# A change to a kernel

A Trainium2 kernel in raw Bass. Each change is traced through the code before it is run; then its result is given, and at the end why.

## The inputs

From the reference program:

~~~python
kernel_name = 'mk_vit_tower_d1_tok_img1024_r4_7b8331'
~~~

The reference program's inputs, by name, type and shape:

~~~text
x: float32 [8, 512, 256, 4]
L0_tok_weight: float32 [256, 4]
L0_tok_weighted_sum: float32 [256, 256]
L0_attn_qkv_w: float32 [768, 256]
L0_attn_qkv_b: float32 [768]
L0_attn_out_w: float32 [256, 256]
L0_attn_out_b: float32 [256]
L0_ffn_Wg: float32 [256, 8]
L0_ffn_bg: float32 [8]
L0_ffn_W1: float32 [8, 256, 1024]
L0_ffn_b1: float32 [8, 1024]
L0_ffn_W2: float32 [8, 1024, 256]
L0_ffn_b2: float32 [8, 256]
~~~

## The kernel

This version passes the check below. Parts that the changes do not touch are left out, as marked.

~~~python
from contextlib import ExitStack
import concourse.bass as bass
from concourse import mybir
F32 = mybir.dt.float32
F32R = mybir.dt.float32r
F16 = mybir.dt.float16
I32 = mybir.dt.int32
ALU = mybir.AluOpType
ACT = mybir.ActivationFunctionType
AX = mybir.AxisListType
P = 128
BATCHES = 8
TOKENS = 512
TT = TOKENS // P
D = 256
DK = D // P
TAPS = 4
XK = D * TAPS // P
HEADS = 16
HD = D // HEADS
GROUPS = HEADS // 4
QKV = 3 * D
EXPERTS = 8
HIDDEN = 1024
HM = HIDDEN // P
CHUNKS = EXPERTS * HM
LAG = 3
HBUFS = 4
UNITS = GROUPS * TT
LN_EPS = 1e-5
NORM_EPS = 1e-12
SCORE_SCALE = HD ** -0.5
ONE_BITS = 127 << 23
EXPONENT = 0x7F800000
RSQRT_GUESS = 0x5F1FFFF9
FIRST_STEP = 0.703952253
FIRST_GAP = 2.38924456
THIRD = 0.375
TOP = 2.0 ** 14
FLOOR = 2.0 ** -40
def attention_order(alone=False, first_ffn=False):
# ... lines 42 to 44 left out
    mix, unit = (FIRST_MIX, [u - 0.6 * sooner for u in UNIT]) if first_ffn else (LATER_MIX, LATER_UNIT)
# ... lines 46 to 50 left out
    steps += [(mix[TT - 1] + 0.5, "ln1", 0), (norm, "qk_norm", 0), (20.0 if later else 24.0, "out_bias", 0)]
    if alone:
        early = ["mix_weights 0", "split_half 0", "mix_weights 1", "split_half 1", "split 1", "split 2",
                 "projections 0", "mix 0", "split 3", "mix 1", "ln1_half 0", "mix 2", "mix 3", "ln1_turn 0", "ln1_turn 1",
                 "ln1_half 1", "qkv 0", "rotate 0", "ln1_turn 2", "qkv 1", "rotate 1", "ln1_turn 3", "qkv 2",
                 "rotate 2", "qkv 3", "rotate 3", "qk_norm 0", "unit 0", "unit 1", "stack 0", "unit 2", "stack 1",
                 "key_turn 0", "key_copy 0", "unit 3", "stack 2", "key_turn 1", "key_copy 1", "stack 3", "key_turn 2",
                 "key_copy 2", "key_turn 3", "key_copy 3", "projections 1"]
        steps = [(0.1 * k, name.split()[0], int(name.split()[1])) for k, name in enumerate(early)]
        steps.append((30.0, "out_bias", 0))
    first, pace, behind = (LATER_FIRST, LATER_PACE, 1.5) if later else (25.6, PACE, 0)
# ... lines 62 to 85 left out
PACE = 0.66
LATER_MIX = [None, None, 0.6, 2.1]
LATER_TURN, LATER_GAP, LATER_NORM = 4.6, 1.45, 11.0
LATER_UNIT = [12.8, 14.1, 15.4, 16.7]
LATER_FIRST, LATER_PACE = 20.2, 0.82
FIRST_MIX = [3.6, 4.3, 5.2, 6.3]
FIRST_ATT = [0.0, 1.7, 2.5, 3.4]
UNIT = [18.55, 19.4, 20.2, 21.0]
PIECES = 4
def bodies():
# ... lines 96 to 99 left out
        at = {2: (None, -7.5, -3.55, -3.5, 0.2, 0.9, 3.2, 3.9),
              3: (-3.8, -1.85, 0.2, 4.5, 4.7, 5.3, 5.9, 6.5),
              6: (0.6, 2.0, 3.2, 3.5, 4.3, 5.0, 5.7, 6.4)}.get(e, (0.6, 2.0, 3.7, 3.9, 4.4, 5.0, 5.7, 6.4))
# ... lines 103 to 120 left out
            while waiting and waiting[0][0] < c + 1:
                order.append(waiting.pop(0)[1:])
        return order
    between = {("scores", 0): [("v_max", 0), ("maxima", 0), ("maxima", 1), ("reduce", 0), ("scales", 0),
                               ("parts", 0), ("parts", 1), ("parts", 2), ("parts", 3)],
               ("scores", 12): [("maxima", 2), ("maxima", 3), ("reduce", 1), ("scales", 1), ("parts", 4), ("parts", 5)],
               ("scores", 20): [("parts", 6), ("parts", 7)], ("scores", 28): [("maxima", 4)],
               ("scores", 10): [("stack_b2", 0)],
               ("split_ahead", 0): [("f1", 0), ("f1", 1), ("f1", 2)],
               ("gates_turn", 0): [("f1", 3)]}
# ... lines 131 to 134 left out
def exps_first(order):
    order = list(order)
    for passed, step in (("parts", ("scores",)), ("f1", ("scores", "gates"))):
        for k in range(len(order) - 1):
            if order[k][0] == passed and order[k + 1][0] in step:
                order[k], order[k + 1] = order[k + 1], order[k]
    return order
class Signal:
    def __init__(self, sem, per_batch):
        self.sem, self.per_batch = sem, per_batch
    def at(self, batch, count):
        return batch * self.per_batch + count
def wait(eng, signal, batch, count):
    value = signal.at(batch, count)
    if not (isinstance(value, int) and value <= 0):
        eng.wait_ge(signal.sem, value)
class Chain:
    def __init__(self, sem):
        self.sem, self.count = sem, 0
    def link(self, eng, ins):
        ins.then_inc(self.sem, 1)
        self.count += 1
        eng.wait_ge(self.sem, self.count)
def build(nc, x_t, mix_w, mix_sum_t, qkv_w_t, qkv_b, out_w_t, out_b, gate_w, gate_b, w1, b1_t, w2, b2,
          rope_cos, rope_sin, unit, out):
    first_order, second_order, merged, last_order = bodies()
    w1_parts = nc.dram_tensor("w1_parts", [EXPERTS, P, 2, DK, HIDDEN], F16, kind="Internal").ap()
    w2_parts = nc.dram_tensor("w2_parts", [EXPERTS, P, 2, HM, D], F16, kind="Internal").ap()
    with ExitStack() as ctx:
        def sb(name, shape, dt=F32):
            return ctx.enter_context(nc.sbuf_tensor(name, shape, dt))
        def bank(name):
            return ctx.enter_context(nc.psum_tensor(name, [P, 512], F32))
        def two_banks(name):
            return ctx.enter_context(nc.psum_tensor(name, [P, 2, 512], F32))
        def sem(name):
            return ctx.enter_context(nc.semaphore(name))
        def signal(name, per_batch):
            return Signal(sem(name), per_batch)
        ident = sb("ident", [P, P])
        mix = sb("mix", [P, 2, XK, D], F32R)
        qkvw = sb("qkvw", [P, 2, DK, QKV], F32R)
        outw = sb("outw", [P, 2, DK, D], F32R)
        qkvb = sb("qkvb", [P, QKV])
# ... lines 179 to 193 left out
        resid = sb("resid", [P, TT, D])
        normed = sb("normed", [P, TT, D])
        turned_h = sb("turned_h", [P, 2, DK, P], F32R)
        turned_l = sb("turned_l", [P, 2, DK, P], F32R)
        qk = sb("qk", [P, TT, 2 * D])
        tmp_a = sb("tmp_a", [P, 2 * D])
        tmp_b = sb("tmp_b", [P, 2 * D])
        stack = sb("stack", [P, 2, HEADS, 4, HD], F16)
        qt = sb("qt", [P, HEADS // 2, TOKENS], F16)
        kt = sb("kt", [P, HEADS // 2, TOKENS], F16)
        v16 = sb("v16", [P, 2, TT, HEADS, 2, HD], F16)
        v32 = v16[:].rearrange("p a t h s d -> p (a t h s d)").bitcast(F32)\
# ... lines 206 to 223 left out
        squares = [probs[0][:, t, :] for t in range(TT)]
# ... lines 225 to 228 left out
        mean = sb("mean", [P, TT])
# ... lines 230 to 232 left out
        y1 = sb("y1", [P, TT * 2 * HEADS])
# ... lines 234 to 241 left out
        wg3 = sb("wg3", [P, TT, 3, EXPERTS], F32R)
        turned_gates = sb("turned_gates", [P, TOKENS], F32R)
# ... lines 244 to 249 left out
        hl = [sb(f"hl{i}", [P, TOKENS], F16) for i in range(HBUFS)]
# ... lines 251 to 253 left out
        pow2 = sb("pow2", [P, 2])
        inv2 = sb("inv2", [P, 2])
        scl = sb("scl", [P, 2])
        vmx = sb("vmx", [P, DK])
        vmxr = sb("vmxr", [P, DK])
        vbound = sb("vbound", [P, 2])
        vscl = sb("vscl", [P, 2])
        both_s = two_banks("bank_s")
        bank_s = [both_s[:, i, :] for i in range(2)]
        bank_m = bank("bank_m")
        bank_o = bank("bank_o")
        both_h = two_banks("bank_h")
        bank_h = [both_h[:, i, :] for i in range(2)]
        bank_f = [bank(f"bank_f{i}") for i in range(2)]
        turn_ps = bank_m[:, :].rearrange("p (k t) -> p k t", t=P)
        tile_ps = [b[:, 0:DK * P].rearrange("p (k t) -> p k t", t=P) for b in (bank_m, bank_o)]
        consts_in = sem("consts_in")
        pool_consts = sem("pool_consts")
        rope_in = sem("rope_in")
        rope_apart = sem("rope_apart")
        qk_apart = sem("qk_apart")
        b2_in = sem("b2_in")
# ... lines 276 to 279 left out
        v_max = sem("v_max")
# ... lines 281 to 286 left out
        maxima = sem("maxima")
        maxima_all = sem("maxima_all")
        maxima_summed = sem("maxima_summed")
        scales = sem("scales")
# ... lines 291 to 302 left out
        resid_out = signal("resid_out", TT)
        ln1_out = signal("ln1_out", TT)
# ... lines 305 to 309 left out
        qkv_out = signal("qkv_out", TT)
        v_out = signal("v_out", TT)
        v_biased = sem("v_biased")
        squared = signal("squared", TT)
        summed = signal("summed", TT)
        qk_unit = signal("qk_unit", TT)
        stack_hi = signal("stack_hi", 2 * TT)
        stack_ready = signal("stack_ready", 2 * TT)
        keys_turned = sem("keys_turned")
        stack_turned = [signal(f"stack_turned{a}", 16 * TT) for a in range(2)]
        scored = signal("scored", 4 * UNITS)
        exped = signal("exped", 2 * UNITS)
        halved = signal("halved", 2 * UNITS)
# ... lines 323 to 342 left out
        att_v = Chain(sem("att_v"))
# ... lines 344 to 353 left out
        def sums_bank(e):
            return (bank_o if e == EXPERTS - 1 else bank_m)[:, 0:3]
        def x_rows(b, t):
            return spare_w1[:, t - 2] if b == 0 and t >= 2 else xraw[t % 2]
        def x_parts(b, t, half):
            return odd_x[half] if b == 0 and t % 2 else (xh[:, half_x[half]], xl[:, half_x[half]])
        def x_landed(eng, b, t):
            if b == 0 and t >= 2:
                eng.wait_ge(x_first[t - 2], 16)
            else:
                wait(eng, x_in[t % 2], b, 16 * (t // 2 + 1) - (16 if b else 0))
        def x_free(eng, b, t, half):
            back = 2 if b == 0 else 1
            if t >= back or b:
                wait(eng, x_used, b, 2 * (t - back) + half + 1)
        def score_banks(n, alone):
            return both_h if alone and n % 2 else both_s
        def qkv_banks(t, alone):
            return bank_h if alone and t % 2 else bank_s
        def key_bank(t):
            return bank_f[t % 2][:, :].bitcast(F16).rearrange("p (h t) -> p h t", t=P)
        def stack_of(b, t):
            if t < 2:
                return stacks[t]
            return more_stacks[:, t - 2] if b == 0 else spare_stacks[t - 2]
        def stack_slots(b, t, a):
            stack_t = stack_of(b, t)
            high, low = ((stack_t[:, 0, :, 0:4:2, :], stack_t[:, 0, :, 1:4:2, :]) if a == 0 else
                         (stack_t[:, 1, :, 0:2, :], stack_t[:, 1, :, 2:4, :]))
            values = units_at[:, t % 2, a * D:(a + 1) * D].rearrange("p (h d) -> p h d", d=HD)
            return high, low, values.unsqueeze(2).broadcast_to([P, HEADS, 2, HD])
        def piece(p, part):
            half, quarter = divmod(p % PIECES, PIECES // 2)
            w = (w2s if half else w1s)[p // PIECES % 2]
            cut = slice(1024 * quarter, 1024 * (quarter + 1))
            return (w[:, part].rearrange("p k n -> p (k n)")[:, cut],
                    raw[:, 2048 * half:2048 * (half + 1)][:, cut], scl[:, half:half + 1])
        def run(eng, steps):
            def ordered(steps_):
                return exps_first(steps_) if eng is nc.scalar else steps_
            for stage, n in ordered(first_order):
                steps(stage, n, 0 if stage == "f1" else None, 0)
            for stage, n in ordered(second_order):
                steps(stage, n, 0, 1)
            for i in range(1, BATCHES - 1):
                for stage, n in ordered(merged):
                    steps(stage, n, i, i + 1)
            for stage, n in last_order:
                steps(stage, n, BATCHES - 1, None)
        taps = raw[:, 0:TAPS * D].rearrange("p (t o) -> p t o", t=TAPS)
        sums = raw[:, TAPS * D:(TAPS + DK) * D].rearrange("p (k o) -> p k o", k=DK)
# ... lines 405 to 414 left out
        def split_pairs(eng, out_ap, in_ap):
            return eng.tensor_copy(out_ap.rearrange("p (h s f) -> p h s f", s=2, f=HD // 2),
                                   in_ap.rearrange("p (h f s) -> p h s f", s=2, f=HD // 2))
        def make_mix(eng, half):
            rows = made.rearrange("p (k o) -> p k o", o=D)
            eng.wait_ge(mix_in[0], 32)
            if half:
                eng.wait_ge(mix_in[1], 16)
            for k in range(XK)[half_x[half]]:
                ins = eng.tensor_tensor(rows[:, k, :], sums[:, k % DK, :], taps[:, k // DK, :], ALU.mult)
            ins.then_inc(mix_made[half], 1)
        @block.sync
        def _(sp):
            def load_x(b, tiles):
                for t in tiles:
                    if b:
                        wait(sp, x_lo, b, 2 * (t - 1))
                        wait(sp, x_hi, b, 2 * (t - 1))
                    sp.dma_start(x_rows(b, t)[:], x_t[b * TT + t])\
                        .then_inc(x_first[t - 2] if b == 0 and t >= 2 else x_in[t % 2].sem, 16)
# ... lines 435 to 454 left out
            def load_raw_w1(e):
                if e:
                    sp.wait_ge(parts_lo, PIECES * (e - 1) + PIECES // 2)
                else:
                    sp.wait_ge(set_lo, 2)
                sp.dma_start(raw[:, 0:2048].rearrange("p (k n) -> p k n", k=DK),
                             w1[e].rearrange("(k p) n -> p k n", p=P)).then_inc(raw_in[0], 16)
            def load_raw_w2(e):
                if e:
                    sp.wait_ge(parts_lo, PIECES * e)
                sp.dma_start(raw[:, 2048:4096].rearrange("p (k n) -> p k n", k=HM),
                             w2[e].rearrange("(k p) n -> p k n", p=P)).then_inc(raw_in[1], 16)
            def load_raw(e):
                load_raw_w1(e)
                load_raw_w2(e)
            def store_parts(e):
                sp.wait_ge(parts_hi, PIECES * (e + 1))
                sp.wait_ge(parts_lo, PIECES * (e + 1))
                sp.dma_start(w1_parts[e], w1s[e % 2][:]).then_inc(parts_out[e % 2], 16)
                sp.dma_start(w2_parts[e], w2s[e % 2][:]).then_inc(parts_out[e % 2], 16)
            def load_expert(b, e):
                s = e % 2
                wait(sp, z_ready, b, HM * (e - 1))
                sp.dma_start(w1s[s][:], w1_parts[e]).then_inc(w1_in[s].sem, 16)
                wait(sp, f2_done, b, HM * (e - 1))
                sp.dma_start(w2s[s][:], w2_parts[e]).then_inc(w2_in[s].sem, 16)
            def turn_stacks(b, tiles):
                for t in tiles:
                    for a in range(2 if b else 1):
                        wait(sp, stack_ready, b, 2 * t + a + 1)
                        if t == 0:
                            wait(sp, scored, b, 0)
                        else:
                            wait(sp, stack_turned[a], b, 16 * t)
                        sp.dma_start_transpose((qt, kt)[a][:, :, t * P:(t + 1) * P],
                                               stack_of(b, t)[:, a].rearrange("p h s d -> p (h s d)"))\
                          .then_inc(stack_turned[a].sem, 16)
            def store(b):
                for half in range(2):
                    tiles = slice(TT // 2 * half, TT // 2 * (half + 1))
                    wait(sp, acc_done, b, EXPERTS * TT - TT // 2 * (1 - half))
                    sp.dma_start(out[b].rearrange("(t p) d -> p t d", p=P)[:, tiles], accs[b % 2][:, tiles])\
                      .then_inc(stored.sem, 16)
            load_raw_w2(0)
            load_raw_w1(0)
            load_x(1, [0, 1])
            turn_stacks(0, range(TT))
            load_raw(1)
            store_parts(0)
            load_raw(2)
# ... lines 505 to 539 left out
        def _(pool):
            def steps(stage, n, fb, ab):
                if stage == "f1" and fb == 0:
                    wait(pool, h_hi, fb, 2 * (n + 1))
                    wait(pool, f2_done, fb, n - HBUFS + 1)
                    pool.tensor_tensor(hl[n % HBUFS][:], h32[n % 2][:], hh[n % HBUFS][:], ALU.subtract)\
                        .then_inc(h_lo.sem, 1)
                elif stage == "projections" and n == 1:
                    for t in range(TT):
                        wait(pool, v_out, ab, t + 1)
                        pool.tensor_tensor(v32[:, t, :, 0, :], v32[:, t, :, 0, :],
                                           qkvb[:, 2 * D:QKV].rearrange("p (h d) -> p h d", d=HD), ALU.add)\
                            .then_inc(v_biased, 1)
                elif stage == "v_scaled":
                    wait(pool, weighed, 1, UNITS)
                    pool.wait_ge(maxima_summed, EXPERTS - 2)
                    pool.memset(v16[:, 0, :, :, 1, :], 1.0)
                    pool.memset(v16[:, 1, :, :, 1, :], 0.0).then_inc(v_filled, 1)
                elif stage == "v_max":
                    pool.wait_ge(v_max, 1)
                    pool.partition_all_reduce(vmxr[:], vmx[:], P, bass.bass_isa.ReduceOp.max).then_inc(v_max_all, 1)
                elif stage == "reduce":
                    pool.wait_ge(maxima, 3 * (n + 1))
                    if n:
                        pool.wait_ge(scales, n)
                    pool.partition_all_reduce(mxr[:], mx[:], P, bass.bass_isa.ReduceOp.max).then_inc(maxima_all, 1)
                elif stage == "out_bias":
                    wait(pool, ln1_out, ab, TT)
                    if fb is None:
                        wait(pool, scored, ab, 2)
                    pool.tensor_tensor(resid[:], resid[:], outb[:].unsqueeze(1).broadcast_to([P, TT, D]),
                                       ALU.add).then_inc(resid_biased.sem, 1)
            pool.memset(v32[:, :, :, 1, :], 1.0).then_inc(pool_consts, 1)
            pool.wait_ge(proj_in[0], 16)
            for k in range(DK):
                ins = split_pairs(pool, qk[:, k, :], apart[:, k, 0:2 * D])
            ins.then_inc(qk_apart, 1)
            pool.wait_ge(rope_in, 16 * 3)
            split_pairs(pool, qkvb[:, 0:2 * D], raw_bias)
            for dst, src in ((cos, raw_cos), (sin, raw_sin)):
                ins = split_pairs(pool, dst[:].rearrange("p t d -> p (t d)"), src)
            ins.then_inc(rope_apart, 1)
            pool.wait_ge(consts_in, 16 * 6)
            pool.tensor_copy(hl[0][:, 0:P], ident[:]).then_inc(pool_consts, 1)
            run(pool, steps)
        @block.scalar
        def _(act):
            def copy(out_ap, in_ap):
                return act.activation(out_ap, in_ap, ACT.Copy)
            def split_x(b, t, halves):
                x_landed(act, b, t)
                for half in halves:
                    x_free(act, b, t, half)
                    copy(x_parts(b, t, half)[0], x_rows(b, t)[:, half_x[half]]).then_inc(x_hi.sem, 1)
            def steps(stage, n, fb, ab):
# ... lines 595 to 604 left out
                elif stage == "projections":
                    act.wait_ge(proj_in[n], 16)
                    if n == 0:
                        copy(qkvw[:, 0, :, 2 * D:QKV], apart[:, :, 2 * D:QKV])
                        act.wait_ge(qk_apart, 1)
                        copy(qkvw[:, 0, :, 0:2 * D], qk[:, 0:DK, :]).then_inc(set_hi, 1)
                    else:
                        copy(outw[:, 0].rearrange("p k n -> p (k n)"), raw_out).then_inc(set_hi, 1)
                elif stage == "mix" and fb is None:
                    wait(act, x_used, ab, 2 * (n + 1))
                    copy(resid[:, n, :], bank_s[n % 2][:, 0:D]).then_inc(resid_out.sem, 1)
                elif stage == "qkv" and fb is None:
                    wait(act, qkv_done, ab, n + 1)
                    if n == 0:
                        act.wait_ge(pool_consts, 1)
                    copy(v32[:, n, :, 0, :],
                         qkv_banks(n, True)[1][:, 0:D].rearrange("p (h d) -> p h d", d=HD)).then_inc(v_out.sem, 1)
                elif stage == "ln1_turn":
                    wait(act, ln1_turned, ab, n + 1)
                    if n >= 2:
                        wait(act, qkv_done, ab, n - 1)
                    wait(act, projected, ab, 0)
                    copy(turned_h[:, n % 2], tile_ps[n % 2]).then_inc(ln1_hi.sem, 1)
                elif stage == "rotate":
                    wait(act, qkv_out, ab, n + 1)
                    wait(act, weighed, ab, 0)
                    act.activation(squares[n], qk[:, n, :], ACT.Square).then_inc(squared.sem, 1)
                elif stage == "stack":
                    wait(act, qk_unit, ab, n + 1)
                    for a in range(2):
                        wait(act, weighed, ab, 0)
                        high, _, unit_qk = stack_slots(ab, n, a)
                        copy(high, unit_qk).then_inc(stack_hi.sem, 1)
                elif stage == "key_copy":
                    act.wait_ge(keys_turned, n + 1)
                    copy(kt[:, :, n * P:(n + 1) * P], key_bank(n)).then_inc(stack_turned[1].sem, 16)
                elif stage == "scores":
                    u, half = divmod(n, 2)
                    if ab < 2:
                        terms = probs[u % 2][:, 2 * half:2 * half + 2, :]
# ... lines 645 to 701 left out
        def _(pe):
            def parts(out_ap, high, low, w, lo_w, start=True, stop=True):
                n = len(high)
                for k in range(n):
                    pe.matmul(out_ap, high[k], w[k], start=start and k == 0, stop=False, skip_group_check=True)
                    pe.matmul(out_ap, high[k], lo_w[k], start=False, stop=False, skip_group_check=True)
                    last = pe.matmul(out_ap, low[k], w[k], start=False, stop=stop and k == n - 1,
                                     skip_group_check=True)
                return last
            def turn(signal_, t, source):
                for k in range(DK):
                    last = pe.transpose(tile_ps[t % 2][:, k, :], source(k), ident[:])
                last.then_inc(signal_.sem, 1)
            def steps(stage, n, fb, ab):
                if stage == "mix_ahead":
                    if ab + 1 < BATCHES:
                        steps("mix", n, fb, ab + 1)
                elif stage == "mix":
                    wait(pe, mixed_out, ab, n - 1)
                    wait(pe, resid_out, ab, n - 1)
                    if ab > 1 and n < 2:
                        wait(pe, h2_out, ab, 0)
                    elif ab == 1 and n < 2 or ab > 1:
                        wait(pe, accn_ready, ab, 0)
                    for half in range(2):
# ... lines 727 to 732 left out
                        last = parts(bank_s[n % 2][:, 0:D], [high[:, k % (XK // 2), :] for k in ks], [low[:, k % (XK // 2), :] for k in ks],
                                     [mix[:, 0, k, :] for k in ks], [mix[:, 1, k, :] for k in ks],
                                     start=half == 0, stop=half == 1)
                        last.then_inc(x_used.sem, 1)
                elif stage == "ln1_turn":
                    wait(pe, ln1_out, ab, n + 1)
                    if n >= 2:
                        wait(pe, ln1_lo, ab, n - 1)
                    elif n == 1:
                        wait(pe, ln2_wide, ab, 0)
                    else:
                        wait(pe, gt_out, ab, 0)
                        if ab == 1:
                            pe.wait_ge(scales, 3)
                    if n == 0 and fb is None:
                        pe.wait_ge(consts_in, 16 * 6)
                    turn(ln1_turned, n, lambda k: normed[:, n, k * P:(k + 1) * P])
                elif stage == "qkv":
# ... lines 751 to 757 left out
                    elif fb is not None:
                        wait(pe, qkv_out, ab, n)
                        wait(pe, v_out, ab, n)
                    at_qk, at_v = qkv_banks(n, fb is None)
# ... lines 762 to 765 left out
                    high = [turned_h[:, n % 2, k, :] for k in range(DK)]
                    low = [turned_l[:, n % 2, k, :] for k in range(DK)]
                    parts(at_qk[:, :], high, low, [qkvw[:, 0, k, 0:2 * D] for k in range(DK)],
                          [qkvw[:, 1, k, 0:2 * D] for k in range(DK)])
                    last = parts(at_v[:, 0:D], high, low, [qkvw[:, 0, k, 2 * D:QKV] for k in range(DK)],
                                 [qkvw[:, 1, k, 2 * D:QKV] for k in range(DK)])
                    last.then_inc(qkv_done.sem, 1)
                elif stage == "key_turn":
                    if n == 0:
                        pe.wait_ge(pool_consts, 2)
                    else:
                        wait(pe, stack_turned[1], ab, 16 * (n - 1))
                    wait(pe, stack_ready, ab, 2 * n + 2)
                    for h in range(HEADS // 2):
                        last = pe.transpose(key_bank(n)[:, h, :],
                                            stack_of(ab, n)[:, 1, 2 * h:2 * h + 2].rearrange("p h s d -> p (h s d)"),
                                            hl[0][:, 0:P])
                    last.then_inc(keys_turned, 1)
                elif stage == "scores":
                    (g, tile), half = divmod(n // 2, TT), n % 2
                    if n == 0:
                        for turned in stack_turned:
                            wait(pe, turned, ab, 16 * TT)
                        wait(pe, qkv_out, ab, TT)
                        wait(pe, v_out, ab, TT)
                    wait(pe, exped, ab, n - (1 if fb is None else 0))
                    for j in range(2):
                        h = 4 * g + 2 * half + j
                        lo = 64 * j
                        pe.matmul(score_banks(n, fb is None)[:, j, :], kt[lo:lo + 64, h // 2, tile * P:(tile + 1) * P],
                                  qt[lo:lo + 64, h // 2, :], start=True, stop=True).then_inc(scored.sem, 1)
                elif stage == "weigh":
                    g, tile = divmod(n, TT)
# ... lines 799 to 842 left out
                elif stage == "project":
# ... lines 844 to 849 left out
                    last = parts(bank_s[n % 2][:, 0:D], [turned_h[:, n % 2, k, :] for k in range(DK)],
                                 [turned_l[:, n % 2, k, :] for k in range(DK)], [outw[:, 0, k, :] for k in range(DK)],
                                 [outw[:, 1, k, :] for k in range(DK)])
                    last.then_inc(projected.sem, 1)
                elif stage == "ln2_turn":
                    wait(pe, ln2_out, ab, n + 1)
                    wait(pe, att_lo, ab, TT)
                    if n >= 2:
# ... lines 858 to 937 left out
        def _(dve):
# ... lines 939 to 951 left out
            def norm_scale(tiles, of):
                st, g, m, v = of[:, tiles], gap[:, tiles], mean[:, tiles], var[:, tiles]
                dve.tensor_tensor(g, st[:, :, 0, 1], st[:, :, 1, 1], ALU.subtract)
                dve.tensor_tensor(m, st[:, :, 0, 1], st[:, :, 1, 1], ALU.add)
                att_v.link(dve, dve.tensor_tensor(v, st[:, :, 0, 2], st[:, :, 1, 2], ALU.add))
                dve.tensor_scalar(m, m, 0.5, None, ALU.mult)
                dve.tensor_scalar(v, v, 1.0 / D, LN_EPS, ALU.mult, ALU.add)
                att_v.link(dve, dve.scalar_tensor_tensor(g, g, 0.25, g, ALU.mult, ALU.mult))
                att_v.link(dve, dve.tensor_tensor(v, v, g, ALU.add))
                rsqrt(v, tiles)
            def split_x(b, t, halves):
                x_landed(dve, b, t)
                for half in halves:
                    high, low = x_parts(b, t, half)
                    wait(dve, x_hi, b, 2 * t + half + 1)
                    x_free(dve, b, t, half)
                    dve.tensor_tensor(low, x_rows(b, t)[:, half_x[half]], high.bitcast(F32), ALU.subtract)\
                        .then_inc(x_lo.sem, 1)
            def relu_low(fb, n):
                if fb == 1 and n == 0:
                    wait(dve, h_lo, fb, 0)
                wait(dve, h_hi, fb, 2 * (n + 1))
                wait(dve, f2_done, fb, n - HBUFS + 1)
                dve.tensor_tensor(hl[n % HBUFS][:], h32[n % 2][:], hh[n % HBUFS][:], ALU.subtract)\
                   .then_inc(h_lo.sem, 1)
            def steps(stage, n, fb, ab):
# ... lines 978 to 1009 left out
                elif stage == "mix":
# ... lines 1011 to 1014 left out
                    else:
                        dve.tensor_copy(resid[:, n, :], bank_s[n % 2][:, 0:D]).then_inc(resid_out.sem, 1)
                    dve.bn_stats(mixed_stats[:, n].rearrange("p h s -> p (h s)"), mixed)\
                       .then_inc(mixed_out.sem, 1)
                elif stage == "ln1":
# ... lines 1020 to 1022 left out
                    for t in range(TT):
                        dve.tensor_scalar(normed[:, t, :], resid[:, t, :], mean[:, t:t + 1], y1[:, t:t + 1],
                                          ALU.subtract, ALU.mult).then_inc(ln1_out.sem, 1)
                elif stage == "ln1_half":
                    wait(dve, mixed_out, ab, TT // 2 * (n + 1))
                    norm_scale(slice(TT // 2 * n, TT // 2 * (n + 1)), mixed_stats)
                    wait(dve, resid_out, ab, TT // 2 * (n + 1))
                    for t in range(TT // 2 * n, TT // 2 * (n + 1)):
                        dve.tensor_scalar(normed[:, t, :], resid[:, t, :], mean[:, t:t + 1], y1[:, t:t + 1],
                                          ALU.subtract, ALU.mult).then_inc(ln1_out.sem, 1)
                elif stage == "ln1_turn":
                    if n == 0 and fb is None:
                        dve.wait_ge(consts_in, 16 * 6)
                    wait(dve, ln1_hi, ab, n + 1)
                    if n >= 2:
# ... lines 1038 to 1041 left out
                elif stage == "qkv":
# ... lines 1043 to 1046 left out
                    if n == 0 and ab == 0:
                        dve.wait_ge(rope_apart, 1)
                        dve.wait_ge(set_lo, 3)
                    dve.tensor_tensor(qk[:, n, :], at_qk[:, :], qkvb[:, 0:2 * D], ALU.add).then_inc(qkv_out.sem, 1)
                    if ab >= 2:
                        values = tmp_b[:, 0:D]
                        wait(dve, summed, ab, n)
# ... lines 1054 to 1060 left out
                                          qkvb[:, 2 * D:QKV].rearrange("p (h d) -> p h d", d=HD), ALU.add)\
                           .then_inc(v_out.sem, 1)
                elif stage == "rotate":
                    row = qk[:, n, :]
                    wait(dve, qkv_out, ab, n + 1)
                    if ab >= 2:
                        wait(dve, v_out, ab, n + 1)
                    dve.tensor_tensor(tmp_a[:].rearrange("p (h d) -> p h d", d=HD),
                                      row.rearrange("p (h d) -> p h d", d=HD),
                                      cos[:, n, :].unsqueeze(1).broadcast_to([P, 2 * HEADS, HD]), ALU.mult)
                    pairs = row.rearrange("p (h s f) -> p h s f", s=2, f=HD // 2)
                    swapped = tmp_b[:].rearrange("p (h s f) -> p h s f", s=2, f=HD // 2)
                    sines = sin[:, n, :].rearrange("p (s f) -> p s f", s=2)
                    for side in range(2):
                        s = sines[:, side].unsqueeze(1).broadcast_to([P, 2 * HEADS, HD // 2])
                        ins = dve.tensor_tensor(swapped[:, :, side], pairs[:, :, 1 - side], s, ALU.mult)
                    att_v.link(dve, ins)
                    wait(dve, squared, ab, n + 1)
                    dve.tensor_tensor(row, tmp_a[:], tmp_b[:], ALU.add)
                    dve.tensor_reduce(ss[:, n, :], squares[n].rearrange("p (h d) -> p h d", d=HD), AX.X, ALU.add)\
                       .then_inc(summed.sem, 1)
                elif stage == "qk_norm":
# ... lines 1083 to 1086 left out
                elif stage == "unit":
                    wait(dve, weighed, ab, 0)
                    if n >= 2:
                        wait(dve, stack_ready, ab, 2 * (n - 1))
                    scale = y1[:, n * 2 * HEADS:(n + 1) * 2 * HEADS].unsqueeze(2)\
                        .broadcast_to([P, 2 * HEADS, HD])
# ... lines 1093 to 1095 left out
                elif stage == "stack":
                    wait(dve, qk_unit, ab, n + 1)
                    for a in range(2):
                        high, low, unit_qk = stack_slots(ab, n, a)
                        wait(dve, stack_hi, ab, 2 * n + a + 1)
                        dve.tensor_tensor(low, unit_qk, high, ALU.subtract).then_inc(stack_ready.sem, 1)
                elif stage == "halves":
                    u, half = divmod(n, 2)
                    high, low = (halves[u % 2][:, part, 2 * half:2 * half + 2, :] for part in range(2))
                    wait(dve, weighed, ab, u - 1)
                    wait(dve, exped, ab, n + 1)
                    half_v.link(dve, dve.tensor_copy(high, exps[n % 3]))
                    dve.tensor_tensor(low, exps[n % 3], high, ALU.subtract).then_inc(halved.sem, 1)
                elif stage == "out_turn":
                    wait(dve, o_turned, ab, n + 1)
                    rows = bank_m[:, :].rearrange("p (t j d) -> p t j d", t=TT, j=4)
                    att_v.link(dve, dve.reciprocal(rc[:], rows[:, :, :, HD]))
# ... lines 1113 to 1234 left out
            def stack_b2():
                dve.wait_ge(b2_in, 16 * 3)
                dve.wait_ge(consts_in, 16 * 6)
                b2_made.link(dve, dve.tensor_copy(b2sb[:], b2raw[:]))
                dve.tensor_reduce(b2low[:], ident[0:3 * EXPERTS, 2 * EXPERTS:3 * EXPERTS], AX.X, ALU.add)
                b2_made.link(dve, dve.scalar_tensor_tensor(b2raw[:], b2sb[:].bitcast(F32), -2.0, b2raw[:],
                                                           ALU.mult, ALU.add))
                b2_made.link(dve, dve.scalar_tensor_tensor(b2sb[:], b2raw[:], b2low[:], b2sb[:].bitcast(F32),
                                                           ALU.mult, ALU.add))
# ... lines 1244 to 1264 left out
_OUTS = [((8, 512, 256), "float32")]
def _rope_tables(np):
    pos = np.arange(TOKENS, dtype=np.float32)
    half = HD // 2
    inv = (np.float32(1.0) / np.power(np.float32(2500), np.arange(half, dtype=np.float32) / np.float32(half)))
    theta = (pos[:, None] * inv.astype(np.float32)[None, :]).astype(np.float32)
    s, c = np.sin(theta), np.cos(theta)
    cos = np.repeat(c, 2, axis=1)
    sin = np.stack([-s, s], axis=-1).reshape(TOKENS, HD)
    return [np.ascontiguousarray(a.reshape(TT, P, HD).transpose(1, 0, 2)).astype(np.float32) for a in (cos, sin)]
def kernel(**inputs):
# ... lines 1276 to 1302 left out
    for name, a in laid.items():
        a = _np.ascontiguousarray(a)
        arrays[f"in_{name}_dram"] = a
        args.append(nc.dram_tensor(f"in_{name}_dram", a.shape, _mybir.dt.from_np(a.dtype), kind="ExternalInput").ap())
    for n, (shape, dtype) in enumerate(_OUTS):
        dt = _mybir.dt.from_np(_np.dtype(dtype))
        args.append(nc.dram_tensor(f"out_{n}_dram", shape, dt, kind="ExternalOutput").ap())
# ... lines 1310 to 1314 left out
~~~

## The check

Each version is built for the chip and then run in the instruction-level simulator with its race detector on. The run must end, and the outputs must be finite and agree with the reference within bounds. A version can fail by a data race, a semaphore race, a deadlock, NaN or inf, wrong values, a read of memory that it has not written, or a refusal by the build. The simulator fills memory that was never written with NaN and refuses most reads of bytes that still belong to an earlier tile. The race detector takes semaphore waits and drains, with what follows from them, as order. Queue order serves between TensorE's matmuls and transposes, except in the row-tile case below; on another engine it does not order a compute instruction's write after an earlier compute instruction's read, whatever the distance. It also counts as data races, when nothing orders them, two engines on one PSUM bank and 32-partition quadrant, reads included; two matmuls from different row tiles of one tiling mode into one bank and quadrant; and two Pool instructions in which different Q7 cores both read or both write the same 16 partitions, the cores being counted from each operand's start partition. A wait on an engine's compute instruction covers its earlier compute instructions. Most reads of SBUF or PSUM bytes last written under another tensor's name are refused, padding included.

## Change 1, to the kernel above

~~~diff
--- before.py
+++ after.py
@@ -51,11 +51,11 @@
     steps += [(mix[TT - 1] + 0.5, "ln1", 0), (norm, "qk_norm", 0), (20.0 if later else 24.0, "out_bias", 0)]
     if alone:
         early = ["mix_weights 0", "split_half 0", "mix_weights 1", "split_half 1", "split 1", "split 2",
-                 "projections 0", "mix 0", "split 3", "mix 1", "ln1_half 0", "mix 2", "mix 3", "ln1_turn 0", "ln1_turn 1",
-                 "ln1_half 1", "qkv 0", "rotate 0", "ln1_turn 2", "qkv 1", "rotate 1", "ln1_turn 3", "qkv 2",
+                 "projections 0", "mix 0", "split 3", "mix 1", "ln1_half 0", "mix 2", "ln1_apply 0", "mix 3",
+                 "ln1_turn 0", "ln1_turn 1", "ln1_half 1", "ln1_apply 1", "qkv 0", "rotate 0", "ln1_turn 2", "qkv 1", "rotate 1", "ln1_turn 3", "qkv 2",
                  "rotate 2", "qkv 3", "rotate 3", "qk_norm 0", "unit 0", "unit 1", "stack 0", "unit 2", "stack 1",
-                 "key_turn 0", "key_copy 0", "unit 3", "stack 2", "key_turn 1", "key_copy 1", "stack 3", "key_turn 2",
-                 "key_copy 2", "key_turn 3", "key_copy 3", "projections 1"]
+                 "key_turn 0", "key_copy 0", "unit 3", "stack 2", "query_turn 2", "stack 3", "query_copy 2",
+                 "query_turn 3", "query_copy 3", "projections 1", "key_turn 1", "key_copy 1"]
         steps = [(0.1 * k, name.split()[0], int(name.split()[1])) for k, name in enumerate(early)]
         steps.append((30.0, "out_bias", 0))
     first, pace, behind = (LATER_FIRST, LATER_PACE, 1.5) if later else (25.6, PACE, 0)
@@ -121,10 +121,12 @@
             while waiting and waiting[0][0] < c + 1:
                 order.append(waiting.pop(0)[1:])
         return order
-    between = {("scores", 0): [("v_max", 0), ("maxima", 0), ("maxima", 1), ("reduce", 0), ("scales", 0),
+    between = {("scores", 1): [("key_turn", 2), ("key_copy", 2)],
+               ("scores", 3): [("key_turn", 3), ("key_copy", 3)],
+               ("scores", 0): [("v_max", 0), ("maxima", 0), ("maxima", 1), ("reduce", 0), ("scales", 0),
                                ("parts", 0), ("parts", 1), ("parts", 2), ("parts", 3)],
-               ("scores", 12): [("maxima", 2), ("maxima", 3), ("reduce", 1), ("scales", 1), ("parts", 4), ("parts", 5)],
-               ("scores", 20): [("parts", 6), ("parts", 7)], ("scores", 28): [("maxima", 4)],
+               ("scores", 15): [("maxima", 2), ("maxima", 3), ("reduce", 1), ("scales", 1), ("parts", 4), ("parts", 5)],
+               ("scores", 23): [("parts", 6), ("parts", 7)], ("scores", 31): [("maxima", 4)],
                ("scores", 10): [("stack_b2", 0)],
                ("split_ahead", 0): [("f1", 0), ("f1", 1), ("f1", 2)],
                ("gates_turn", 0): [("f1", 3)]}
@@ -254,6 +256,7 @@
         pow2 = sb("pow2", [P, 2])
         inv2 = sb("inv2", [P, 2])
         scl = sb("scl", [P, 2])
+        shift = sb("shift", [P, TT])
         vmx = sb("vmx", [P, DK])
         vmxr = sb("vmxr", [P, DK])
         vbound = sb("vbound", [P, 2])
@@ -269,6 +272,7 @@
         tile_ps = [b[:, 0:DK * P].rearrange("p (k t) -> p k t", t=P) for b in (bank_m, bank_o)]
         consts_in = sem("consts_in")
         pool_consts = sem("pool_consts")
+        idle_tile = sem("idle_tile")
         rope_in = sem("rope_in")
         rope_apart = sem("rope_apart")
         qk_apart = sem("qk_apart")
@@ -316,6 +320,10 @@
         stack_hi = signal("stack_hi", 2 * TT)
         stack_ready = signal("stack_ready", 2 * TT)
         keys_turned = sem("keys_turned")
+        queries_turned = sem("queries_turned")
+        shifted = sem("shifted")
+        bias_hi = sem("bias_hi")
+        bias_lo = sem("bias_lo")
         stack_turned = [signal(f"stack_turned{a}", 16 * TT) for a in range(2)]
         scored = signal("scored", 4 * UNITS)
         exped = signal("exped", 2 * UNITS)
@@ -372,6 +380,8 @@
             return bank_h if alone and t % 2 else bank_s
         def key_bank(t):
             return bank_f[t % 2][:, :].bitcast(F16).rearrange("p (h t) -> p h t", t=P)
+        def query_bank(t):
+            return (bank_m, bank_o)[t % 2][:, :].bitcast(F16).rearrange("p (h t) -> p h t", t=P)
         def stack_of(b, t):
             if t < 2:
                 return stacks[t]
@@ -498,7 +508,7 @@
             load_raw_w2(0)
             load_raw_w1(0)
             load_x(1, [0, 1])
-            turn_stacks(0, range(TT))
+            turn_stacks(0, range(TT // 2))
             load_raw(1)
             store_parts(0)
             load_raw(2)
@@ -569,6 +579,7 @@
                         wait(pool, scored, ab, 2)
                     pool.tensor_tensor(resid[:], resid[:], outb[:].unsqueeze(1).broadcast_to([P, TT, D]),
                                        ALU.add).then_inc(resid_biased.sem, 1)
+            pool.memset(hl[1][:], 0.0).then_inc(idle_tile, 1)
             pool.memset(v32[:, :, :, 1, :], 1.0).then_inc(pool_consts, 1)
             pool.wait_ge(proj_in[0], 16)
             for k in range(DK):
@@ -613,19 +624,28 @@
                 elif stage == "mix" and fb is None:
                     wait(act, x_used, ab, 2 * (n + 1))
                     copy(resid[:, n, :], bank_s[n % 2][:, 0:D]).then_inc(resid_out.sem, 1)
+                    if n == 1:
+                        act.wait_ge(pool_consts, 1)
+                        copy(wg3[:, 0, 0, 0:1], v32[:, 0, 0, 1, 0:1])
+                        act.wait_ge(rope_apart, 1)
+                        copy(turned_gates[:], qkvb[:, 0:2 * D]).then_inc(bias_hi, 1)
                 elif stage == "qkv" and fb is None:
                     wait(act, qkv_done, ab, n + 1)
-                    if n == 0:
-                        act.wait_ge(pool_consts, 1)
+                    act.activation(squares[n], qkv_banks(n, True)[0][:, :], ACT.Square).then_inc(squared.sem, 1)
                     copy(v32[:, n, :, 0, :],
                          qkv_banks(n, True)[1][:, 0:D].rearrange("p (h d) -> p h d", d=HD)).then_inc(v_out.sem, 1)
+                elif stage == "ln1_apply":
+                    act.wait_ge(shifted, n + 1)
+                    for t in range(TT // 2 * n, TT // 2 * (n + 1)):
+                        act.activation(normed[:, t, :], resid[:, t, :], ACT.Identity, bias=shift[:, t:t + 1],
+                                       scale=y1[:, t:t + 1]).then_inc(ln1_out.sem, 1)
                 elif stage == "ln1_turn":
                     wait(act, ln1_turned, ab, n + 1)
                     if n >= 2:
                         wait(act, qkv_done, ab, n - 1)
                     wait(act, projected, ab, 0)
                     copy(turned_h[:, n % 2], tile_ps[n % 2]).then_inc(ln1_hi.sem, 1)
-                elif stage == "rotate":
+                elif stage == "rotate" and fb is not None:
                     wait(act, qkv_out, ab, n + 1)
                     wait(act, weighed, ab, 0)
                     act.activation(squares[n], qk[:, n, :], ACT.Square).then_inc(squared.sem, 1)
@@ -638,6 +658,10 @@
                 elif stage == "key_copy":
                     act.wait_ge(keys_turned, n + 1)
                     copy(kt[:, :, n * P:(n + 1) * P], key_bank(n)).then_inc(stack_turned[1].sem, 16)
+                elif stage == "query_copy" and n == 2:
+                    wait(act, stack_turned[0], ab, 16)
+                    act.wait_ge(queries_turned, 1)
+                    copy(qt[:, :, n * P:(n + 1) * P], query_bank(n)).then_inc(stack_turned[0].sem, 16)
                 elif stage == "scores":
                     u, half = divmod(n, 2)
                     if ab < 2:
@@ -708,6 +732,9 @@
                     last = pe.matmul(out_ap, low[k], w[k], start=False, stop=stop and k == n - 1,
                                      skip_group_check=True)
                 return last
+            def idle_products(count, bank_=bank_f[0]):
+                for _ in range(count):
+                    pe.matmul(bank_[:, :], hl[1][:, 0:P], hl[1][:, :], start=True, stop=True, skip_group_check=True)
             def turn(signal_, t, source):
                 for k in range(DK):
                     last = pe.transpose(tile_ps[t % 2][:, k, :], source(k), ident[:])
@@ -717,6 +744,9 @@
                     if ab + 1 < BATCHES:
                         steps("mix", n, fb, ab + 1)
                 elif stage == "mix":
+                    if n == 0 and fb is None:
+                        pe.wait_ge(idle_tile, 1)
+                        idle_products(20)
                     wait(pe, mixed_out, ab, n - 1)
                     wait(pe, resid_out, ab, n - 1)
                     if ab > 1 and n < 2:
@@ -734,6 +764,8 @@
                                      [mix[:, 0, k, :] for k in ks], [mix[:, 1, k, :] for k in ks],
                                      start=half == 0, stop=half == 1)
                         last.then_inc(x_used.sem, 1)
+                    if n == TT - 1 and fb is None:
+                        idle_products(4)
                 elif stage == "ln1_turn":
                     wait(pe, ln1_out, ab, n + 1)
                     if n >= 2:
@@ -766,10 +798,17 @@
                     high = [turned_h[:, n % 2, k, :] for k in range(DK)]
                     low = [turned_l[:, n % 2, k, :] for k in range(DK)]
                     parts(at_qk[:, :], high, low, [qkvw[:, 0, k, 0:2 * D] for k in range(DK)],
-                          [qkvw[:, 1, k, 0:2 * D] for k in range(DK)])
+                          [qkvw[:, 1, k, 0:2 * D] for k in range(DK)], stop=fb is not None)
+                    if fb is None:
+                        pe.wait_ge(bias_lo, 1)
+                        for row in (0, 32):
+                            pe.matmul(at_qk[:, :], wg3[row:row + 1, 0, 0, 0:1].broadcast_to([1, P]),
+                                      turned_gates[row:row + 1, :], start=False, stop=row == 32, skip_group_check=True)
                     last = parts(at_v[:, 0:D], high, low, [qkvw[:, 0, k, 2 * D:QKV] for k in range(DK)],
                                  [qkvw[:, 1, k, 2 * D:QKV] for k in range(DK)])
                     last.then_inc(qkv_done.sem, 1)
+                    if fb is None:
+                        idle_products(1 if n < TT - 1 else 16)
                 elif stage == "key_turn":
                     if n == 0:
                         pe.wait_ge(pool_consts, 2)
@@ -781,11 +820,25 @@
                                             stack_of(ab, n)[:, 1, 2 * h:2 * h + 2].rearrange("p h s d -> p (h s d)"),
                                             hl[0][:, 0:P])
                     last.then_inc(keys_turned, 1)
+                    if n == 0:
+                        idle_products(4, bank_f[1])
+                elif stage == "query_turn":
+                    wait(pe, stack_ready, ab, 2 * n + 1)
+                    for h in range(HEADS // 2):
+                        last = pe.transpose(query_bank(n)[:, h, :],
+                                            stack_of(ab, n)[:, 0, 2 * h:2 * h + 2].rearrange("p h s d -> p (h s d)"),
+                                            hl[0][:, 0:P])
+                    last.then_inc(queries_turned, 1)
+                    if n == 2:
+                        idle_products(2, bank_f[1])
                 elif stage == "scores":
                     (g, tile), half = divmod(n // 2, TT), n % 2
+                    if fb is None and g == 0 and half == 0:
+                        wait(pe, stack_turned[1], ab, 16 * (tile + 1))
                     if n == 0:
-                        for turned in stack_turned:
-                            wait(pe, turned, ab, 16 * TT)
+                        wait(pe, stack_turned[0], ab, 16 * TT)
+                        if fb is not None:
+                            wait(pe, stack_turned[1], ab, 16 * TT)
                         wait(pe, qkv_out, ab, TT)
                         wait(pe, v_out, ab, TT)
                     wait(pe, exped, ab, n - (1 if fb is None else 0))
@@ -851,6 +904,8 @@
                                  [turned_l[:, n % 2, k, :] for k in range(DK)], [outw[:, 0, k, :] for k in range(DK)],
                                  [outw[:, 1, k, :] for k in range(DK)])
                     last.then_inc(projected.sem, 1)
+                    if n == TT - 1 and fb is None:
+                        idle_products(16)
                 elif stage == "ln2_turn":
                     wait(pe, ln2_out, ab, n + 1)
                     wait(pe, att_lo, ab, TT)
@@ -1023,13 +1078,17 @@
                     for t in range(TT):
                         dve.tensor_scalar(normed[:, t, :], resid[:, t, :], mean[:, t:t + 1], y1[:, t:t + 1],
                                           ALU.subtract, ALU.mult).then_inc(ln1_out.sem, 1)
+                elif stage == "ln1_apply" and n == 0:
+                    dve.wait_ge(bias_hi, 1)
+                    low_row = turned_gates[32:33, :]
+                    dve.tensor_tensor(low_row, qkvb[32:33, 0:2 * D], low_row.bitcast(F32), ALU.subtract)\
+                       .then_inc(bias_lo, 1)
                 elif stage == "ln1_half":
                     wait(dve, mixed_out, ab, TT // 2 * (n + 1))
                     norm_scale(slice(TT // 2 * n, TT // 2 * (n + 1)), mixed_stats)
-                    wait(dve, resid_out, ab, TT // 2 * (n + 1))
-                    for t in range(TT // 2 * n, TT // 2 * (n + 1)):
-                        dve.tensor_scalar(normed[:, t, :], resid[:, t, :], mean[:, t:t + 1], y1[:, t:t + 1],
-                                          ALU.subtract, ALU.mult).then_inc(ln1_out.sem, 1)
+                    cut = slice(TT // 2 * n, TT // 2 * (n + 1))
+                    dve.scalar_tensor_tensor(shift[:, cut], mean[:, cut], -1.0, y1[:, cut], ALU.mult, ALU.mult)\
+                       .then_inc(shifted, 1)
                 elif stage == "ln1_turn":
                     if n == 0 and fb is None:
                         dve.wait_ge(consts_in, 16 * 6)
@@ -1047,7 +1106,9 @@
                     if n == 0 and ab == 0:
                         dve.wait_ge(rope_apart, 1)
                         dve.wait_ge(set_lo, 3)
-                    dve.tensor_tensor(qk[:, n, :], at_qk[:, :], qkvb[:, 0:2 * D], ALU.add).then_inc(qkv_out.sem, 1)
+                    if fb is not None:
+                        dve.tensor_tensor(qk[:, n, :], at_qk[:, :], qkvb[:, 0:2 * D], ALU.add)\
+                           .then_inc(qkv_out.sem, 1)
                     if ab >= 2:
                         values = tmp_b[:, 0:D]
                         wait(dve, summed, ab, n)
@@ -1061,20 +1122,28 @@
                                           qkvb[:, 2 * D:QKV].rearrange("p (h d) -> p h d", d=HD), ALU.add)\
                            .then_inc(v_out.sem, 1)
                 elif stage == "rotate":
-                    row = qk[:, n, :]
-                    wait(dve, qkv_out, ab, n + 1)
+                    row = source = qk[:, n, :]
+                    if fb is None:
+                        source = qkv_banks(n, True)[0][:, :]
+                        wait(dve, squared, ab, n + 1)
+                    else:
+                        wait(dve, qkv_out, ab, n + 1)
                     if ab >= 2:
                         wait(dve, v_out, ab, n + 1)
                     dve.tensor_tensor(tmp_a[:].rearrange("p (h d) -> p h d", d=HD),
-                                      row.rearrange("p (h d) -> p h d", d=HD),
+                                      source.rearrange("p (h d) -> p h d", d=HD),
                                       cos[:, n, :].unsqueeze(1).broadcast_to([P, 2 * HEADS, HD]), ALU.mult)
-                    pairs = row.rearrange("p (h s f) -> p h s f", s=2, f=HD // 2)
+                    pairs = source.rearrange("p (h s f) -> p h s f", s=2, f=HD // 2)
                     swapped = tmp_b[:].rearrange("p (h s f) -> p h s f", s=2, f=HD // 2)
                     sines = sin[:, n, :].rearrange("p (s f) -> p s f", s=2)
                     for side in range(2):
                         s = sines[:, side].unsqueeze(1).broadcast_to([P, 2 * HEADS, HD // 2])
                         ins = dve.tensor_tensor(swapped[:, :, side], pairs[:, :, 1 - side], s, ALU.mult)
-                    att_v.link(dve, ins)
+                    if fb is None:
+                        ins.then_inc(qkv_out.sem, 1)
+                        wait(dve, qkv_out, ab, n + 1)
+                    else:
+                        att_v.link(dve, ins)
                     wait(dve, squared, ab, n + 1)
                     dve.tensor_tensor(row, tmp_a[:], tmp_b[:], ALU.add)
                     dve.tensor_reduce(ss[:, n, :], squares[n].rearrange("p (h d) -> p h d", d=HD), AX.X, ALU.add)\
@@ -1106,6 +1175,10 @@
                     wait(dve, exped, ab, n + 1)
                     half_v.link(dve, dve.tensor_copy(high, exps[n % 3]))
                     dve.tensor_tensor(low, exps[n % 3], high, ALU.subtract).then_inc(halved.sem, 1)
+                elif stage == "query_copy" and n == 3:
+                    wait(dve, stack_turned[0], ab, 16)
+                    dve.wait_ge(queries_turned, 2)
+                    dve.tensor_copy(qt[:, :, n * P:(n + 1) * P], query_bank(n)).then_inc(stack_turned[0].sem, 16)
                 elif stage == "out_turn":
                     wait(dve, o_turned, ab, n + 1)
                     rows = bank_m[:, :].rearrange("p (t j d) -> p t j d", t=TT, j=4)
~~~

### Trace

1. Hunks in order.
- Orders: adds `ln1_apply`, `query_turn/copy 2,3`; `key_turn/copy 1` move last; `key_turn/copy 2,3` go beside scores 1 and 3; maxima and parts move to scores 15, 23, 31.
- New tile `shift` [P,4]; semaphores `idle_tile`, `queries_turned`, `shifted`, `bias_hi`, `bias_lo`; `query_bank` on `bank_m`, `bank_o`.
- SP: `turn_stacks(0, range(2))`.
- Pool: memset of `hl[1]`.
- ACT: writes `wg3[:,0,0,0:1]` and `turned_gates` at mix 1; Square reads the qk bank; `ln1_apply` writes `normed`; `query_copy 2`.
- PE: `idle_products` into `bank_f[0]`, `bank_f[1]`; two bias matmuls at rows 0 and 32 into `at_qk`; `query_turn`; per-tile key waits in scores.
- DVE: low bias row; `shift`; qk bias add dropped for batch 0; rotate reads PSUM; `query_copy 3`.

2. Bias matmuls, first trip. For batch 0 (`fb is None`), `qkv 0` has `at_qk = qkv_banks(0, True)[0] = bank_s[0]`, shape [128,512] fp32, one bank, all four quadrants. PE issues:
- `parts`: 6 matmuls with K=128, the first with `start=True`.
- `pe.wait_ge(bias_lo, 1)`.
- A matmul with `wg3[0:1,0,0,0:1].broadcast_to([1,P])` and `turned_gates[0:1,:]`.
- A matmul with `wg3[32:33,...]` and `turned_gates[32:33,:]`.

Both bias matmuls have K=1, M=128, N=512. The Trainium skill, "TensorE: Matmul & The Clock Gate", states that the row position of a matmul's tile comes from the partition where lhsT and rhs start, and that small-K matmuls sliced at 32i land in distinct row groups and run concurrently. The first is therefore at row tile 0 and the second at row tile 32, with the same shapes and so the same tiling mode.

3. Is anything between those two matmuls? The loop `for row in (0, 32):` holds one `pe.matmul` call, with no `then_inc` and no wait; `wait_ge(bias_lo, 1)` stands before the loop and concerns DVE's row. The check says queue order serves between TensorE instructions except across row tiles, and counts two matmuls from different row tiles of one mode into one bank and quadrant as a data race. The Trainium skill, "PSUM — Partial Sum Buffer", reports that such a pair raises the collision error on the chip at 4 or more fp32 columns. Here there are 512. The passing scores stage also uses two row tiles (`lo = 64 * j`), but writes `[:, j, :]`, a separate bank each; the bias pair shares `at_qk[:, :]`. The same pair repeats at n=1 (`bank_h[0]`), n=2 (`bank_s[0]`) and n=3 (`bank_h[0]`). This race holds on every schedule that reaches `qkv 0`.

4. Does the build refuse these operands first? `wg3` and `turned_gates` are both F32R in SBUF, the starts 0 and 32 are legal tile positions, and the output is one bank. The stationary operand has a free step of 0; the Trainium skill does not say whether a matmul accepts it, so a refusal stays possible but unshown. On DVE, `qkvb[32:33, 0:512]` and `low_row` both start at partition 32, so the two SBUF inputs share a quadrant.

5. Writers of the bias operands. Pool's `memset(v32[:,:,:,1,:], 1.0)` gives `pool_consts` 1, which ACT awaits before reading `v32[:,0,0,1,0:1]`. `rope_apart` covers Pool's write of `qkvb[:,0:512]`. ACT's increment of `bias_hi` covers its earlier `wg3` copy; DVE waits `bias_hi`, then raises `bias_lo`, which PE waits on. All read bytes are written under their own names and ordered. The high part on row 0 plus the low part on row 32 sums to the bias if `qkvb` rows are equal, as the old add across partitions implies.

6. `ln1_apply`. ACT reads `shift`, `y1`, `resid` after `shifted >= n+1`. The removed wait was DVE's `resid_out`. ACT itself wrote `resid[:, t]` in `mix`, reading `bank_s[n % 2]`. Is that write ordered before ACT's read? The order would come through DVE: `ln1_half` waits `mixed_out >= 2(n+1)`, raised by `bn_stats`. DVE's mix lines 1011 to 1014 are left out, so whether `bn_stats` waits `resid_out` is not printed. If it reads the bank it must be ordered against ACT's copy of that bank, so a chain is plausible; this place stays open and would also be a data race. `shift` reads `mean` (covered by later `att_v.link` calls) and `y1` from `rsqrt`, which is left out; the old `tensor_scalar` read `y1` after only a `resid_out` wait, which does not order DVE's own write, so the link lies inside `rsqrt`. `ln1_out` still counts 4 for batch 0.

7. Early idle products. Twenty matmuls read `hl[1]` after `idle_tile >= 1` and write `bank_f[0]`; zeros give zeros. Those after mix 3 and after each qkv precede `key_turn 0` in the PE queue, all full-array. No printed ACT or DVE line reads `bank_f[0]` before `key_copy 0`. After `key_turn 0` and `query_turn 2` the idles go to `bank_f[1]`, while ACT's `key_copy 0` reads `bank_f[0]`, and `key_turn 1` overwrites `bank_f[1]` later in the queue. No conflict there.

8. PSUM readers in qkv and rotate. ACT squares the qk bank after `qkv_done >= n+1`; DVE reads the same bank after `squared >= n+1`, so they are serial. ACT's next copy reads the v bank, a different one. `qkv_out` now rises from the last DVE read, values 1 to 4, and DVE's own wait replaces the link. PE's reuse at n=2 of `bank_s[0]` depends on lines 751 to 757, left out. The Square no longer has the `weighed` wait, whose value is 0 for batch 0.

9. `stack_turned[0]`, batch 0. The increments are DMA tile 0 (16), DMA tile 1 (issued after SP sees 16), ACT `query_copy 2` and DVE `query_copy 3` (each after seeing 16). All waits at 16 are met only by tile 0's DMA, since the others follow that wait. The next wait is 64, which needs all four. No semaphore race there.

10. `stack_turned[1]`. ACT adds 16 per `key_copy`. `key_turn 2` waits 16, freeing `bank_f[0]`; `key_turn 3` waits 32, freeing `bank_f[1]`. Scores n=0, 2, 4, 6 wait 16, 32, 48, 64. `key_turn 2` sits beside scores 1, before n=4, and `key_turn 3` beside scores 3, before n=6. No cycle shows. `query_bank(2)` is `bank_m`, last read as `tile_ps[0]` by the ln1 copies; `stack_ready >= 5` comes from DVE after its own read, and ACT's copy precedes the `stack_hi` increments DVE waited on.

11. Late idles after `project 3` write `bank_f[0]` and read `hl[1]`. The writers of `hl[1]` in `f1 1` and the FFN use of `bank_f` are partly left out; this comes far later than step 3.

12. Weighing. The pair at rows 0 and 32 into one bank is printed in full, unordered, and met at `qkv 0` on every schedule. Only the open `resid` read of step 6 could come earlier at run time, and it is the same class. A build refusal of the zero-step weight would precede both but rests on unknown builder behaviour. The forecast is a data race on `bank_s[0]`.

Verdict before the run: it fails with a data race (chance of passing: 10 in 100).

### Result

The version failed with a data race.

~~~text
PsumBankConflict: PSUM bank conflict (core 0): PE WRITE(bank_s) and the earlier PE WRITE(bank_s) both use PSUM bank 0, partitions 0-31, and nothing orders them: the earlier instruction is PE instruction #131 and engine PE is only synchronized with PE instructions through #122. PSUM collision: two Tensor Engine matmuls from different row tiles (stationary operands at SBUF partitions 0 and 32, tiling mode 32x128) write the same PSUM bank quadrant (partitions 0-127 and 0-127) without ordering. The PE array runs different row tiles of one tiling mode concurrently; on trn2 this is NRT error 1004 (PSUM_COLLISION) at 4 or more fp32 columns per matmul and silently wrong sums at 1-2 columns.
Prior Instruction I-5359 :  PE Matmult wait:S[bias_lo]>=1 out=[dt.float32@bank_s_set:[[1024, 128], [1, 512]]] in=[dt.float32r@turned_gates_set:[[512, 1], [1, 512]], dt.float32r@wg3_set:[[96, 1], [0, 128]]] start_tensor_calc=False stop_tensor_calc=False tile_size=(32, 128) tile_position=(0, 0) 
Current Instruction I-5360 :  PE Matmult out=[dt.float32@bank_s_set:[[1024, 128], [1, 512]]] in=[dt.float32r@turned_gates_set+16384:[[512, 1], [1, 512]], dt.float32r@wg3_set+3072:[[96, 1], [0, 128]]] start_tensor_calc=False stop_tensor_calc=True tile_size=(32, 128) tile_position=(32, 0) 
~~~

## Trying a fix

Step 3 found it: the message's I-5359 and I-5360 are the `row` 0 and `row` 32 bias matmuls into `bank_s`, positions (0, 0) and (32, 0), mode 32x128. The second needs a wait on the first's completion; `bias_lo` can count it, in all four trips.

~~~diff
--- before.py
+++ after.py
@@ -803,6 +803,11 @@
                         pe.wait_ge(bias_lo, 1)
                         for row in (0, 32):
-                            pe.matmul(at_qk[:, :], wg3[row:row + 1, 0, 0, 0:1].broadcast_to([1, P]),
-                                      turned_gates[row:row + 1, :], start=False, stop=row == 32, skip_group_check=True)
+                            if row:
+                                pe.wait_ge(bias_lo, n + 2)
+                            ins = pe.matmul(at_qk[:, :], wg3[row:row + 1, 0, 0, 0:1].broadcast_to([1, P]),
+                                            turned_gates[row:row + 1, :], start=False, stop=row == 32,
+                                            skip_group_check=True)
+                            if row == 0:
+                                ins.then_inc(bias_lo, 1)
                     last = parts(at_v[:, 0:D], high, low, [qkvw[:, 0, k, 2 * D:QKV] for k in range(DK)],
                                  [qkvw[:, 1, k, 2 * D:QKV] for k in range(DK)])
~~~

DVE raises `bias_lo` to 1, and the row-0 matmul of trip n raises it to n + 2, which the row-32 matmul awaits. Counts run from 1 to 5, every increment is counted or follows the earlier waits, and no semaphore or tile is added. The first matmul never depends on the second, so no cycle arises. The remaining risk is a later fault that this one hid, such as the `resid` read of step 6 or a left-out user of `wg3`. Chance of passing: 77 in 100.

The patched version failed with a data race.

~~~text
RaceCondition: Single-core race (core 0)
WRITE(tmp_a) without proper synchronization with prior op READ(tmp_a) which is DVE instruction #65, but this WRITE is only synchronized with DVE instructions through #64.
Prior Instruction I-20952 : DVE TensorTensor wait:S[squared]>=1 out=[dt.float32@qk_set:[[2048, 128], [1, 512]]] in=[dt.float32@tmp_a_set:[[512, 128], [1, 512]], dt.float32@tmp_b_set:[[512, 128], [1, 512]]] op=AluOpType.add 
Current Instruction I-20959 : DVE TensorTensor wait:S[squared]>=2 out=[dt.float32@tmp_a_set:[[512, 128], [1, 512]]] in=[dt.float32@bank_h_set:[[1024, 128], [1, 512]], dt.float32@cos_set+16:[[64, 128], [0, 32], [1, 16]]] op=AluOpType.mult 
~~~

### A second try, on top of the first

The bias race is gone; a second fault that it hid now shows. In I-20952, DVE #65, `rotate 0` reads `tmp_a` and `tmp_b` for its add into `qk`. I-20959 in `rotate 1` overwrites `tmp_a`, synchronized only through #64. Before the change, DVE's `qkv 1` add raised `qkv_out` after `rotate 0`, and `rotate 1` waited for it, which covered the earlier add. The change drops that add for batch 0 and moves `qkv_out` into `rotate`, so its wait precedes the add. `squared` comes from ACT and does not cover it. A repair can wait on the previous `rotate` itself: its `tensor_reduce` raises `summed` after the add, so waiting for `summed` at n also protects `tmp_b` and the remaining trips.

~~~diff
--- before.py
+++ after.py
@@ -1131,4 +1131,5 @@
                     if fb is None:
                         source = qkv_banks(n, True)[0][:, :]
+                        wait(dve, summed, ab, n)
                         wait(dve, squared, ab, n + 1)
                     else:
~~~

For batch 0 the waits are at 0, 1, 2 and 3; the first is skipped, and each other count was raised by an earlier `rotate` in DVE's own queue, so no deadlock can follow. The wait covers the add before the reduction, and later increments come after the wait. Both scratch tiles are closed. A third fault may still hide in later stages, such as `query_turn` or a left-out user of the banks or `hl[1]`. Chance of passing: 76 in 100.

The patched version passed the check.

The runs confirm both causes: the first message went with the `bias_lo` wait, and the second with the `summed` wait, after which the check passed; the patched version was not run on a chip. The patch cures both. It gives up the overlap of the two bias matmuls, since PE waits between them in all four trips. `summed` also makes `rotate` wait for the previous reduction, slightly more than the scratch tiles need.

## Why change 1 failed

The first rule comes from the check: queue order does not order matmuls from different row tiles of one mode into one bank and quadrant. The Trainium skill, "PSUM — Partial Sum Buffer", agrees and reports error 1004 at 4 or more fp32 columns, so a chip would be harmed too. Before the change, DVE's add of `qkvb` supplied the bias, with no bias matmul.

The second rule is also the check's: on DVE, queue order does not order a write after an earlier read, whatever the distance. The wait on `qkv_out` at the head of `rotate` protected the scratch tiles before; nothing printed shows harm on a chip from losing it.

The trace in hindsight. Step 3 decided it, on the tile positions from step 2.

Step 4's doubt is settled: the build accepted the zero-step weight, printed as `[0, 128]`. Step 6's open `resid` read was not reported, and the patched version passes with those lines kept; that settles nothing about the chip. Steps 6, 8 and 11 rested on left-out lines.

Step 8 was right that DVE's own wait replaces the link, but missed what the old opening wait on `qkv_out` had covered across trips. The second run showed it.

To carry over. When a change adds matmuls from different row tiles of one tiling mode, such as K=1 operands that start at partitions 0 and 32, compare their PSUM outputs: if they share a bank and quadrant, queue order does not separate them. A wait on the first matmul's completion, outputs in separate banks or quadrants, or one row tile for both removes the conflict. When a change moves or drops a semaphore increment, check which earlier reads and writes of reused tiles its wait had covered.
